# A change to a kernel

A Trainium2 kernel in raw Bass. Each change is traced through the code before it is run; then its result is given, and at the end why.

## The inputs

From the reference program:

~~~python
kernel_name = 'mk_perceiver_d1_seqx_r2_f82b91'
~~~

The reference program's inputs, by name, type and shape:

~~~text
x: float32 [16, 64, 512]
ctx_1024: float32 [16, 1601, 512]
mask_1x1xSxS2_if1: int32 [1, 1, 64, 1601]
L0_xattn_w_q: float32 [512, 512]
L0_xattn_b_q: float32 [512]
L0_xattn_w_k: float32 [512, 512]
L0_xattn_b_k: float32 [512]
L0_xattn_w_v: float32 [512, 512]
L0_xattn_b_v: float32 [512]
L0_xattn_w_o: float32 [512, 512]
L0_xattn_b_o: float32 [512]
L0_attn_wq: float32 [512, 512]
L0_attn_bq: float32 [512]
L0_attn_wk: float32 [512, 512]
L0_attn_bk: float32 [512]
L0_attn_wv: float32 [512, 512]
L0_attn_bv: float32 [512]
L0_attn_wo: float32 [512, 512]
L0_attn_bo: float32 [512]
L0_attn_rot_cos: float32 [2048, 16]
L0_attn_rot_sin: float32 [2048, 16]
L0_ffn_w_gate: float32 [2048, 512]
L0_ffn_w_up: float32 [2048, 512]
L0_ffn_w_down: float32 [512, 2048]
~~~

## The kernel

This version passes the check below. Parts that the changes do not touch are left out, as marked.

~~~python
from contextlib import ExitStack
import numpy as np
import concourse.bass as bass
import concourse.mybir as mybir
P = 128
B, S, D = 16, 64, 512
H, DK = 16, 32
S2 = 1601
FF = 2048
NC = D // DK
FFN_W = FF * D // 128
KC = D // P
ROWS = B * S
RT = ROWS // P
G = D // P
PAIRS = H // 2
CH = -(-S2 // P)
S2P = S2 + S2 % 2
SB = 4
SW = -(-S2P // (2 * SB)) * 2
S2W = SB * SW
TILE_CHUNKS = [3, 3, 3, 4]
TILES = len(TILE_CHUNKS)
TILE_OFF = [P * sum(TILE_CHUNKS[:j]) for j in range(TILES)]
TILE_COLS = [min(S2P, TILE_OFF[j] + P * TILE_CHUNKS[j]) - TILE_OFF[j] for j in range(TILES)]
TILE_MAX = max(TILE_COLS)
TILE_C0 = [sum(TILE_CHUNKS[:j]) for j in range(TILES)]
LATE_V = range(TILE_C0[-1], CH)
EARLY_K = range(0, 2)
BANK = 512
BIG = 3.0e38
MASKED = 1.0e9
PADDED = 4.0e9
EPS = 1e-5
QSCALE = float(DK) ** -0.5
MAGIC = 1.5 * 2.0 ** 23
# ... lines 37 to 40 left out
ALU = mybir.AluOpType
ACT = mybir.ActivationFunctionType
AX = mybir.AxisListType
def chunk_rows(c):
    return min(P, S2 - P * c)
class Ring:
    def __init__(self, banks, engines):
        self.banks, self.engines = banks, engines
    def bank(self, n):
        return self.banks[n % len(self.banks)]
    def emptied(self, n):
        return sum(e == self.engines[n] for e in self.engines[:n + 1])
def batch_fills(last):
    out = []
    for j in range(TILES):
        if j:
            out += [("k", j, g) for g in range(G)]
        if j < TILES - 1:
            out += [("v", j, c) for c in range(TILE_C0[j], TILE_C0[j] + TILE_CHUNKS[j])]
    out += [("v", TILES - 1, c) for c in LATE_V[0:2]]
    for p in range(PAIRS - 1):
        out += [("v", TILES - 1, c) for c in LATE_V[p + 2:p + 3]]
        out += [("t", p, q) for q in range(4)]
    if not last:
        out += [("k", 0, g) for g in EARLY_K]
    out += [("t", PAIRS - 1, q) for q in range(4)]
    if not last:
        out += [("k", 0, g) for g in range(G) if g not in EARLY_K]
    return out
def build(nc, x, ctx, mask, xw_q, xb_q, xw_k, xb_k, xw_v, xb_v, xw_o, xb_o,
          aw_q, ab_q, aw_k, ab_k, aw_v, ab_v, aw_o, ab_o, rot_c, rot_s,
          w_gate, w_up, w_down, out):
    with ExitStack() as whole:
        def sem(name):
            return whole.enter_context(nc.semaphore(name))
        PS = whole.enter_context(nc.psum_tensor("PS", [P, 8, BANK], F32))
        base = -(-nc.sbuf_base // 32) * 32
        size = (nc.sbuf_usable_end - base) // 32 * 32
        whole.enter_context(nc.sbuf_tensor("slab", [P, size], mybir.dt.uint8))
        base = -(-base // 32) * 32
        class Area:
            def __init__(self, start, end=size):
                self.at, self.end = start, end
            def put(self, name, shape, dt=F32):
                n = int(np.prod(shape[1:])) * (2 if dt == BF16 else 4)
                t = nc.alloc_sbuf_tensor_at(name, shape, dt, offset=base + self.at)
                self.at += -(-n // 32) * 32
                assert self.at <= self.end, (name, self.at, self.end)
                return t
        fixed = Area(0)
        ident = fixed.put("ident", [P, P])
# ... lines 92 to 99 left out
        c_raw = [one.put(f"c_raw{i}", [P, KC, TILE_MAX]) for i in range(2)]
        c_hi = [one.put(f"c_hi{i}", [P, KC, TILE_MAX], F32R) for i in range(2)]
        low = Area(c_at)
        c_lo = [low.put(f"c_lo{i}", [P, KC, TILE_MAX], F32R) for i in range(2)]
# ... lines 104 to 111 left out
        tick = one.put("tick", [P, 1])
# ... lines 113 to 115 left out
        prob = [one.put(f"prob{i}", [P, S2W]) for i in range(2)]
        probT = [one.put(f"probT{i}", [P, CH, P]) for i in range(4)]
# ... lines 118 to 179 left out
        bias_ready = sem("bias_ready")
        mask_step = sem("mask_step")
        q_ready = sem("q_ready")
        c_loaded = [sem(f"c_loaded{i}") for i in range(2)]
        hi_ready, lo_ready = sem("hi_ready"), sem("lo_ready")
        tile_done = sem("tile_done")
        filled = sem("filled")
        emptied_act, emptied_dve = sem("emptied_act"), sem("emptied_dve")
        key_hi_ready = sem("key_hi_ready")
        qblk_zero = sem("qblk_zero")
        pads_ready = sem("pads_ready")
        ones_ready = sem("ones_ready")
        spread_step = sem("spread_step")
        qblk_ready = sem("qblk_ready")
        qk_done = sem("qk_done")
        capped = sem("capped")
        pv_done = sem("pv_done")
        o_taken = sem("o_taken")
        exp_done = sem("exp_done")
# ... lines 199 to 202 left out
        OB = 7
        PRE_FILLS = [("x", t) for t in range(RT)] + [("q", g, h) for g in range(G) for h in range(2)] \
# ... lines 205 to 208 left out
        NF = len(body_fills[False])
        ring = Ring([4, 5, 6], ["dve" if f[0] == "k" else "act" if n % 2 == 0 else "dve"
                                for n, f in enumerate(body_fills[False])])
        NE = {e: ring.engines.count(e) for e in ("act", "dve")}
        PRE_E = {e: pre_ring.engines.count(e) for e in ("act", "dve")}
        PRE_F = len(PRE_FILLS)
        PRE_K, NK = G, TILES * G
        def wait_bank_free(pe, b, n):
            if n >= 3:
                prev, back = n - 3, 0
            else:
                prev, back = max(m for m in range(NF) if m % 3 == n), 1
            e = ring.engines[prev]
            pe.wait_ge(emptied[e], b * NE[e] + (PRE_E[e] + ring.emptied(prev) - back * NE[e]))
        def wait_fill_emptied(eng, b, n):
            e = ring.engines[n]
            eng.wait_ge(emptied[e], b * NE[e] + (PRE_E[e] + ring.emptied(n)))
        def wait_filled(eng, b, n):
            eng.wait_ge(filled, b * NF + (PRE_F + n + 1))
        def by_bank(t):
            return t[:, :].rearrange("p (n c) -> p n c", n=SB)
        def scores_of(p):
            return PS[:, SB0:SB0 + SB, 0:SW]
        def split_products(pe, psum, pairs):
            n = len(pairs)
            for i, (lh, ll, rh, rl) in enumerate(pairs):
                pe.matmul(psum, lh, rh, start=(i == 0), stop=False)
                pe.matmul(psum, lh, rl, start=False, stop=False)
                last = pe.matmul(psum, ll, rh, start=False, stop=(i == n - 1))
            return last
        def key_fill(pe, bank, j, g):
            cols = TILE_COLS[j]
            gs = slice(g * P, (g + 1) * P)
            return split_products(pe, PS[:, bank, 0:cols], [
                (wk_hi[:, k, gs], wk_lo[:, k, gs], c_hi[j % 2][:, k, 0:cols], c_lo[j % 2][:, k, 0:cols])
                for k in range(KC)])
        def value_fill(pe, bank, j, c):
            m = chunk_rows(c)
            cs = slice((c - TILE_C0[j]) * P, (c - TILE_C0[j]) * P + m)
            return split_products(pe, PS[0:m, bank, :], [
                (c_hi[j % 2][:, k, cs], c_lo[j % 2][:, k, cs], wv_hi[:, k, :], wv_lo[:, k, :])
                for k in range(KC)])
        def pe_batch(pe, b, last):
            fills = body_fills[last]
            at = {f: n for n, f in enumerate(fills)}
            def scores(p):
                if p == 0:
                    pe.wait_ge(qblk_ready, b + 1)
                    wait_fill_emptied(pe, b, at[("k", TILES - 1, G - 1)])
                pe.wait_ge(capped, b * PAIRS + (p + 1))
                for q in range(SB):
                    keys_of = slice(q * SW, (q + 1) * SW)
                    mm = split_products(pe, PS[:, SB0 + q, 0:SW], [
                        (qblk_hi[:, p, :], qblk_lo[:, p, :], kT_hi[:, p // 2, keys_of], kT_lo[:, p // 2, keys_of])])
                mm.then_inc(qk_done, 1)
            def turn(p):
                pe.wait_ge(prob_ready, b * PAIRS + (p + 1))
                for q in range(4):
                    n = at[("t", p, q)]
                    wait_bank_free(pe, b, n)
                    for c in range(4 * q, min(4 * q + 4, CH)):
                        m = chunk_rows(c)
                        mm = pe.transpose(PS[0:m, ring.bank(n), (c % 4) * P:(c % 4) * P + P],
                                          prob[p % 2][:, c * P:c * P + m], ident[:, :])
                    mm.then_inc(filled, 1)
            def weigh(g, half):
                if half == 0:
                    for q in range(4):
                        wait_fill_emptied(pe, b, at[("t", 2 * g + 1, q)])
                    pe.wait_ge(o_taken, b * G + (g + 1))
                for c in (range(0, 7), range(7, CH))[half]:
                    m = chunk_rows(c)
                    for i in range(2):
                        p = 2 * g + i
                        mm = pe.matmul(PS[64 * i:64 * i + 64, OB, 0:P],
                                       v_sb[0:m, c, 64 * p:64 * p + 64], probT[p % 4][0:m, c, :],
                                       start=(c == 0), stop=(c == CH - 1))
                if half == 1:
                    mm.then_inc(pv_done, 1)
            def keys(j, groups):
                for g in groups:
                    n = at[("k", j, g)]
                    wait_bank_free(pe, b, n)
                    key_fill(pe, ring.bank(n), j, g).then_inc(filled, 1)
            def values(j, chunks):
                for c in chunks:
                    n = at[("v", j, c)]
                    wait_bank_free(pe, b, n)
                    value_fill(pe, ring.bank(n), j, c).then_inc(filled, 1)
            for j in range(TILES):
                if j:
                    pe.wait_ge(hi_ready, b * TILES + (j + 1))
                    pe.wait_ge(lo_ready, b * TILES + (j + 1))
                    keys(j, range(G))
                if j < TILES - 1:
                    values(j, range(TILE_C0[j], TILE_C0[j] + TILE_CHUNKS[j]))
            values(TILES - 1, LATE_V[0:1])
            scores(0)
            values(TILES - 1, LATE_V[1:2])
            for p in range(1, PAIRS):
                scores(p)
                values(TILES - 1, LATE_V[p + 1:p + 2])
                if p >= 3:
                    weigh((p - 3) // 2, (p - 3) % 2)
                turn(p - 1)
            weigh(G - 2, 1)
            if not last:
                pe.wait_ge(hi_ready, b * TILES + (TILES + 1))
                pe.wait_ge(lo_ready, b * TILES + (TILES + 1))
                keys(0, EARLY_K)
            turn(PAIRS - 1)
            if not last:
                keys(0, range(EARLY_K[-1] + 1, G))
            weigh(G - 1, 0)
            weigh(G - 1, 1)
        def empty_key(eng_name, eng, src, j, g):
            cols = slice(TILE_OFF[j], TILE_OFF[j] + TILE_COLS[j])
            hi, lo = kT_hi[:, g, cols], kT_lo[:, g, cols]
            src = src[:, 0:TILE_COLS[j]]
            if eng_name == "act":
                return eng.activation(hi, src, ACT.Identity, bias=bk_col[:, g:g + 1])
            return eng.scalar_tensor_tensor(out=lo, in0=src, scalar=bk_col[:, g:g + 1], in1=hi.bitcast(F32),
                                            op0=ALU.add, op1=ALU.subtract)
        def copy(eng_name, eng, dst, src):
            if eng_name == "act":
                return eng.activation(dst, src, ACT.Copy)
            return eng.tensor_copy(dst, src)
        def fills_before_key(n):
            return sum(f[0] == "k" for f in body_fills[False][:n])
        def empty_fill(eng_name, eng, b, n, fill):
            kind, j, i = fill
            wait_filled(eng, b, n)
            if kind == "k":
                if j == 0:
                    eng.wait_ge(qk_done, b * PAIRS + PAIRS)
                key = PRE_K + 1 + fills_before_key(n)
                if eng_name == "act":
                    empty_key(eng_name, eng, PS[:, ring.bank(n), :], j, i).then_inc(key_hi_ready, 1)
                    return
                eng.wait_ge(key_hi_ready, b * NK + key)
                ins = empty_key(eng_name, eng, PS[:, ring.bank(n), :], j, i)
            elif kind == "v":
                if j == 0:
                    eng.wait_ge(pv_done, b * G + 1)
                m = chunk_rows(i)
                ins = copy(eng_name, eng, v_sb[0:m, i, :], PS[0:m, ring.bank(n), :])
            else:
                if j >= 4:
                    eng.wait_ge(pv_done, b * G + j // 2)
                else:
                    eng.wait_ge(pv_done, b * G + 1)
                if i < 3:
                    dst = probT[j % 4][:, 4 * i:4 * i + 4, :].rearrange("p c n -> p (c n)")
                    src = PS[:, ring.bank(n), :]
                else:
                    m = chunk_rows(CH - 1)
                    dst, src = probT[j % 4][0:m, CH - 1, :], PS[0:m, ring.bank(n), 0:P]
                ins = copy(eng_name, eng, dst, src)
            ins.then_inc(emptied[eng_name], 1)
        def side_batch(eng_name, eng, b, last):
            fills = body_fills[last]
            at = {f: n for n, f in enumerate(fills)}
            value_fills = [("v", TILES - 1, c) for c in LATE_V]
            def empty(which):
                for n, f in enumerate(fills):
                    if (ring.engines[n] == eng_name or f[0] == "k") and which(f):
                        empty_fill(eng_name, eng, b, n, f)
            def split(j):
                jj, nb = j % TILES, j // TILES
                cols = TILE_COLS[jj]
                hi = c_hi[jj % 2][:, :, 0:cols]
                eng.wait_ge(tile_done_fill(b, j - 2)[0], tile_done_fill(b, j - 2)[1])
                if eng_name == "act":
                    eng.wait_ge(c_loaded[jj % 2], b * (16 * TILES // 2) + 16 * (nb * TILES // 2 + jj // 2 + 1))
                    eng.activation(hi, c_raw[jj % 2][:, :, 0:cols], ACT.Copy).then_inc(hi_ready, 1)
                else:
                    eng.wait_ge(hi_ready, b * TILES + (j + 1))
                    eng.tensor_tensor(c_lo[jj % 2][:, :, 0:cols], c_raw[jj % 2][:, :, 0:cols],
                                      hi.bitcast(F32), ALU.subtract).then_inc(lo_ready, 1)
            def tile_done_fill(b, j):
                n = at[("v", j, TILE_C0[j] + TILE_CHUNKS[j] - 1)]
                return filled, b * NF + (PRE_F + n + 1)
            def soften(p):
                if eng_name == "dve":
                    eng.wait_ge(qk_done, b * PAIRS + (p + 1))
                    if p >= 2:
                        wait_filled(eng, b, at[("t", p - 2, 3)])
                    eng.memset(tick[:, :], 0.0)
                    eng.tensor_tensor_reduce(by_bank(prob[p % 2]), scores_of(p), by_bank(nmask), 1.0, BIG,
                                             ALU.add, ALU.min, nmax[:, p % 2:p % 2 + 1]).then_inc(capped, 1)
                else:
                    eng.wait_ge(capped, b * PAIRS + (p + 2))
                    eng.activation(prob[p % 2][:, :], prob[p % 2][:, :], ACT.Exp, scale=-1.0,
                                   bias=nmax[:, p % 2:p % 2 + 1],
                                   accum_out=rsum[:, p % 2:p % 2 + 1]).then_inc(exp_done, 1)
            def normalise(p):
                if eng_name == "dve":
                    eng.wait_ge(exp_done, b * PAIRS + (p + 1))
                    eng.reciprocal(rinv[:, p % 2:p % 2 + 1], rsum[:, p % 2:p % 2 + 1]).then_inc(rinv_ready, 1)
                    eng.wait_ge(rinv_ready, b * PAIRS + (p + 1))
                    eng.tensor_scalar(prob[p % 2][:, :], prob[p % 2][:, :], rinv[:, p % 2:p % 2 + 1], None,
                                      ALU.mult).then_inc(prob_ready, 1)
            def take_output(g):
                if eng_name == "act":
                    eng.wait_ge(pv_done, b * G + (g + 2))
                    for i in range(4):
                        r = slice(32 * i, 32 * i + 32)
                        ins = eng.activation(featT[r, g, bass.ds(b * S, S)],
                                             PS[r, OB, 64 * (i % 2):64 * (i % 2) + 64],
                                             ACT.Identity, bias=bv_col[r, g:g + 1])
                    ins.then_inc(o_taken, 1)
            empty(lambda f: f[0] == "v" and f[1] == 0)
            for j in range(1, TILES - 1):
                empty(lambda f, j=j: f[0] == "k" and f[1] == j)
                empty(lambda f, j=j: f == ("v", j, TILE_C0[j]))
                split(j + 1)
                empty(lambda f, j=j: f[0] == "v" and f[1] == j and f[2] > TILE_C0[j])
            empty(lambda f: f[0] == "k" and f[1] == TILES - 1)
            empty(lambda f: f in value_fills[0:1])
            soften(0)
            empty(lambda f: f in value_fills[1:2])
            normalise(0)
            for p in range(1, PAIRS):
                soften(p)
                empty(lambda f, p=p: f in value_fills[p + 1:p + 2])
                empty(lambda f, p=p: f[0] == "t" and f[1] == p - 1)
                normalise(p)
                if p == 5 and not last:
                    split(TILES)
                if p >= 4 and p % 2 == 0:
                    take_output((p - 4) // 2)
            take_output(G - 2)
            if not last:
                empty(lambda f: f[0] == "k" and f[1] == 0 and f[2] in EARLY_K)
            empty(lambda f: f[0] == "t" and f[1] == PAIRS - 1)
            if not last:
                empty(lambda f: f[0] == "k" and f[1] == 0 and f[2] not in EARLY_K)
                split(TILES + 1)
                if eng_name == "dve":
                    spread_q(eng, b + 1, b * 2 + 2)
            take_output(G - 1)
        def spread_q(dve, b, count):
            q_b = featT[:, :, bass.ds(b * S, S)]
            dve.tensor_tensor(q_b, q_b, row_on[:, :].unsqueeze(1).to_broadcast([P, G, S]),
                              ALU.mult).then_inc(spread_step, 1)
            def block(t, i):
                return t[32 * i:32 * i + 32, :, :].rearrange("p (g t) c -> p g t c", t=2)[
                    :, :, i // 2, 64 * (i % 2):64 * (i % 2) + 64]
            dve.wait_ge(spread_step, count + 1)
            dve.memset(tick[:, :], 0.0)
            for i in range(4):
                ins = dve.tensor_copy(block(qblk_hi, i), featT[32 * i:32 * i + 32, :, bass.ds(b * S, S)])
            ins.then_inc(spread_step, 1)
            dve.wait_ge(spread_step, count + 2)
            for i in range(4):
                ins = dve.tensor_tensor(block(qblk_lo, i), featT[32 * i:32 * i + 32, :, bass.ds(b * S, S)],
                                        block(qblk_hi, i).bitcast(F32), ALU.subtract)
            ins.then_inc(qblk_ready, 1)
        def load_tile(sp, b, j):
            cols = TILE_COLS[j]
            src = ctx[b, :, :, TILE_OFF[j]:TILE_OFF[j] + cols] if isinstance(b, int) else \
                ctx[bass.ds(b, 1), :, :, TILE_OFF[j]:TILE_OFF[j] + cols].rearrange("o p k c -> p (o k) c")
            sp.dma_start(c_raw[j % 2][:, :, 0:cols], src).then_inc(c_loaded[j % 2], 16)
        def empty_pre(name, eng, n, f):
            src = PS[:, pre_ring.bank(n), :]
# ... lines 474 to 495 left out
            def link(ins):
                n[0] += 1
                ins.then_inc(step, 1)
# ... lines 499 to 542 left out
        SMALL_LOADS = [(bias_rep["xo"], xb_o), (bias_rep["v"], ab_v), (bias_rep["o"], ab_o), (bq_c, ab_q),
                       (bk_c, ab_k), (rc, rot_c), (rs, rot_s)]
        SMALLS = len(SMALL_LOADS)
        v_scratch = nc.dram_tensor("v_scratch", [ROWS, D], F32).ap()
        SUM_STEPS, TOTAL_STEPS, SCALE_STEPS = [0, 5, 10], [1, 6, 11], [1, 6, 11]
        WEIGHT_STEPS, CLAMP_STEPS = [2, 7, 12], [2, 7, 12]
# ... lines 549 to 562 left out
        V_READ = (B - 1) * NF + PRE_F + 1 + body_fills[True].index(("v", TILES - 1, CH - 1))
        K_READ = (B - 1) * NF + PRE_F + 1 + body_fills[True].index(("k", TILES - 1, G - 1))
        STEPS = 2 * PAIRS
        def pe_tail(pe):
            def ring_wait(r, em, n):
                if n >= len(r.banks):
                    prev = n - len(r.banks)
                    pe.wait_ge(em[r.engines[prev]], r.emptied(prev))
            def chunks4(psum, lhs, rhs):
                for k in range(KC):
                    mm = pe.matmul(psum, lhs(k), rhs(k), start=(k == 0), stop=(k == KC - 1))
                return mm
            pe.wait_ge(o_taken, B * G + 1)
            for n, (kind, t, _) in enumerate(FILLS2):
                ring_wait(ring2, emptied2, n)
# ... lines 578 to 592 left out
                else:
                    if t == 0:
                        pe.wait_ge(aw_loaded[kind], 16)
                    for half in range(2):
                        c = 2 * t + half
                        for k in range(KC):
                            for j in range(4):
                                mm = pe.matmul(bank[32 * j:32 * j + 32, half * 256:half * 256 + 256],
                                               aw[kind][:, k, DK * c:DK * c + DK],
                                               featT[:, k, j * 256:(j + 1) * 256],
                                               start=(k == 0), stop=(k == KC - 1))
                mm.then_inc(filled2, 1)
            pe.wait_ge(emptied2["act"], ring2.engines.count("act"))
            pe.wait_ge(emptied2["dve"], ring2.engines.count("dve"))
            for st in range(STEPS + 2):
                if st < STEPS:
# ... lines 609 to 612 left out
                    for hh in range(2):
                        for i in range(2):
                            at = ((2 * u + i) * H + 2 * hp + hh) * 4
                            mm = pe.matmul(PS[64 * i:64 * i + 64, 4 + st % 2, hh * 256:hh * 256 + 256],
                                           q2[:, at:at + 4, :].rearrange("p r c -> p (r c)"),
                                           kd[st % 2][:, i, hh, :, :].rearrange("p j k -> p (j k)"),
                                           start=True, stop=True)
                    mm.then_inc(s2_done, 1)
                if 1 <= st <= STEPS:
                    t = st - 1
# ... lines 623 to 626 left out
                    for q in range(4):
                        mm = pe.transpose(PS[:, 6 + t % 2, q * P:(q + 1) * P], src[:, q * P:(q + 1) * P], ident[:, :])
                    mm.then_inc(turned2, 1)
                if st >= 2:
                    t = st - 2
# ... lines 632 to 637 left out
                    for hh in range(2):
                        for jj in range(2):
                            for par in range(2):
                                h = 2 * hp + hh
                                half = slice(64 * par, 64 * par + 64)
                                mm = pe.matmul(PS[:, 2 * jj + par, (h % 8) * 64:(h % 8) * 64 + 64],
                                               pT2[t % 2][half, 2 * hh + jj, :],
                                               v2[half, jj, 2 * u:2 * u + 2, h, :], start=True, stop=True)
                    mm.then_inc(pv2_done, 1)
            for n, (kind, t, _) in enumerate(FILLS3):
                ring_wait(ring3, emptied3, n)
# ... lines 649 to 669 left out
                elif kind in ("gate", "up"):
                    t, i = t
                    w = tern_gate if kind == "gate" else tern_up
                    if (t, i) == (0, 0):
                        pe.wait_ge(tern_ready, 1 if kind == "gate" else 2)
                        pe.wait_ge(emptied3["act"], ring3.emptied(at3[("x", RT - 1)]))
                    mm = chunks4(bank, lambda k: hqT[:, k, t * P:(t + 1) * P],
# ... lines 677 to 683 left out
                else:
# ... lines 685 to 687 left out
                    for c in range(FF // P):
                        mm = pe.matmul(bank, gqT[t % 2][:, c, :], tern_down[:, c * D:(c + 1) * D],
                                       start=(c == 0), stop=(c == FF // P - 1))
                mm.then_inc(filled3, 1)
        def act_tail(act):
            act.wait_ge(ln2_step, RT + 2)
# ... lines 694 to 709 left out
            def scale_weights(i, raw):
                act.wait_ge(wmean_step, 2 * i + 2)
                for q in range(4):
                    part = slice(q * FF, (q + 1) * FF)
                    act.activation(raw[:, part], raw[:, part], ACT.Copy, scale=wscale[:, i:i + 1],
                                   bias=MAGIC).then_inc(w_scaled, 1)
# ... lines 716 to 764 left out
            def total(i):
                pool.wait_ge(wsum_ready, i + 1)
                pool.partition_all_reduce(wtot[:, i:i + 1], wsum[:, i:i + 1], P,
                                          bass.bass_isa.ReduceOp.add).then_inc(wtot_ready, 1)
# ... lines 769 to 781 left out
        def dve_tail(dve):
            for n, (kind, t, e) in enumerate(FILLS2):
                if kind == "h" and t == 0:
# ... lines 785 to 787 left out
                    for i in range(RT):
                        dve.tensor_scalar(h_sb[:, i, :], x_res[:, i, :], mv2[:, i, 0:1], r2[4][:, i:i + 1],
                                          ALU.subtract, ALU.mult).then_inc(h_ready, 1)
                    dve.tensor_tensor(rsq[:, 0:1], rc[:, :], rc[:, :], ALU.mult).then_inc(gain_step, 1)
                    dve.tensor_tensor(rsq[:, 1:2], rs[:, :], rs[:, :], ALU.mult).then_inc(gain_step, 1)
# ... lines 793 to 795 left out
                    dve.wait_ge(gain_step, 3)
                    dve.tensor_scalar(bq_s[:, :], bq_c[:, :], qgain[:, 0:1], None, ALU.mult).then_inc(gain_step, 1)
                if e != "dve":
                    continue
# ... lines 800 to 816 left out
            def weigh_up(i, raw):
                dve.wait_ge(raw_loaded[i], 16)
                dve.tensor_reduce(wsum[:, i:i + 1], raw[:, :], AX.X, ALU.add,
                                  apply_absolute_value=True).then_inc(wsum_ready, 1)
            def weight_scale(i):
                dve.wait_ge(wtot_ready, i + 1)
                dve.tensor_scalar(wmean[:, i:i + 1], wtot[:, i:i + 1], 1.0 / (FF * D), 1e-5, ALU.mult,
                                  ALU.max).then_inc(wmean_step, 1)
                dve.wait_ge(wmean_step, 2 * i + 1)
                dve.reciprocal(wscale[:, i:i + 1], wmean[:, i:i + 1]).then_inc(wmean_step, 1)
            def clamp_weights(i, raw):
                for q in range(4):
                    part = slice(q * FF, (q + 1) * FF)
                    dve.wait_ge(w_scaled, 4 * i + q + 1)
                    dve.tensor_scalar(raw[:, part], raw[:, part], MAGIC + 1.0, MAGIC - 1.0, ALU.min,
                                      ALU.max).then_inc(w_clamped, 1)
            def ternary(i, raw, tern):
                dve.wait_ge(w_clamped, 4 * i + 4)
                dve.tensor_scalar(tern[:, :], raw[:, :], -MAGIC, None, ALU.add).then_inc(tern_ready, 1)
            def take_outputs(r):
                u, half = divmod(r, 2)
                dve.wait_ge(pv2_done, 4 * r + 4)
                dve.wait_ge(rl2_ready, 4 * r + 4)
                for j in range(4):
                    for i in range(2):
                        rows = slice(64 * i, 64 * i + 64)
                        o = h_sb[rows, 2 * j + u, half * 256:half * 256 + 256].rearrange("p (h d) -> p h d", d=DK)
                        src = PS[rows, j, :].rearrange("p (h i d) -> p h i d", i=2, d=DK)[:, :, i, :]
                        w = rl2[rows, u, 8 * half:8 * half + 8, j].unsqueeze(2).to_broadcast([64, 8, DK])
                        ins = dve.tensor_tensor(o, src, w, ALU.mult)
                ins.then_inc(o2_taken, 1)
            for st in range(STEPS + 1):
                if st < STEPS:
                    bank = PS[:, 4 + st % 2, :].rearrange("p (a k) -> p a k", k=S)
                    dve.wait_ge(s2_done, st + 1)
                    dve.tensor_reduce(m2[:, st % 2, :], bank, AX.X, ALU.max).then_inc(max2_ready, 1)
                    dve.wait_ge(max2_ready, st + 1)
                    if st >= 2:
                        dve.wait_ge(turned2, st - 1)
                    dve.tensor_tensor(p2[st % 2][:, :, :], bank,
                                      m2[:, st % 2, :].unsqueeze(2).to_broadcast([P, 8, S]),
                                      ALU.subtract).then_inc(shifted2, 1)
                if st >= 1:
                    t = st - 1
# ... lines 861 to 882 left out
            for n, (kind, t, e) in enumerate(FILLS3):
                src = PS[:, ring3.bank(n), :]
                if kind == "x" and t == 0:
                    layernorm_stats(dve, x_res, emptied3["dve"], RT, st2, mv2, r2, ln3_step, ln3_sqrt, 1, 0)
                    for i in range(RT):
                        dve.tensor_scalar(h_sb[:, i, :], x_res[:, i, :], mv2[:, i, 0:1], r2[4][:, i:i + 1],
                                          ALU.subtract, ALU.mult).then_inc(h3_ready, 1)
                    dve.wait_ge(h3_ready, RT)
                    dve.tensor_reduce(am[:, :], h_sb[:, :, :], AX.X, ALU.max,
                                      apply_absolute_value=True).then_inc(quant_step, 1)
                    dve.wait_ge(quant_step, 1)
                    dve.tensor_scalar(am[:, :], am[:, :], 1e-5, None, ALU.max).then_inc(quant_step, 1)
                    dve.wait_ge(quant_step, 2)
                    dve.reciprocal(qs[:, :], am[:, :]).then_inc(quant_step, 1)
                    dve.tensor_scalar(dq[:, :], am[:, :], 1.0 / 127.0, None, ALU.mult).then_inc(quant_step, 1)
                    dve.wait_ge(quant_step, 4)
                    dve.tensor_scalar(qs[:, :], qs[:, :], 127.0, None, ALU.mult).then_inc(quant_step, 1)
                    dve.tensor_scalar(dq_gate[:, :], dq[:, :], wmean[:, 0:1], None, ALU.mult).then_inc(quant_step, 1)
                    dve.tensor_scalar(dq_up[:, :], dq[:, :], wmean[:, 1:2], None, ALU.mult).then_inc(quant_step, 1)
                    dve.wait_ge(quant_step, 7)
                    for i in range(RT):
# ... lines 904 to 908 left out
                        dve.tensor_scalar(hq[i % 2][:, :], q_tmp[i % 2][:, :], -MAGIC, 127.0, ALU.add,
                                          ALU.min).then_inc(quantised, 1)
                if e != "dve":
                    continue
# ... lines 913 to 916 left out
                elif kind == "up":
# ... lines 918 to 923 left out
                    if i == FF // BANK - 1:
# ... lines 925 to 928 left out
                        dve.wait_ge(gquant_step, 4 * t + 1)
                        dve.tensor_scalar(am2[:, t:t + 1], am2[:, t:t + 1], 1e-5, None, ALU.max).then_inc(gquant_step, 1)
                        dve.wait_ge(gquant_step, 4 * t + 2)
                        dve.reciprocal(qs2[:, t:t + 1], am2[:, t:t + 1]).then_inc(gquant_step, 1)
                        dve.tensor_scalar(dq2[:, t:t + 1], am2[:, t:t + 1], wmean[:, 2:3], 1.0 / 127.0, ALU.mult,
                                          ALU.mult).then_inc(gquant_step, 1)
                        dve.wait_ge(gquant_step, 4 * t + 4)
                        dve.tensor_scalar(qs2[:, t:t + 1], qs2[:, t:t + 1], 127.0, None, ALU.mult).then_inc(grounded, 1)
                        dve.wait_ge(grounded, 2 * t + 1)
                        dve.tensor_scalar(row, row, qs2[:, t:t + 1], MAGIC, ALU.mult, ALU.add).then_inc(grounded, 1)
# ... lines 939 to 941 left out
                        dve.tensor_scalar(gq[t % 2][:, :], row, -MAGIC, 127.0, ALU.add,
                                          ALU.min).then_inc(gquantised, 1)
                else:
                    dve.wait_ge(filled3, n + 1)
                    dve.scalar_tensor_tensor(out=x_res[:, t, :], in0=src, scalar=dq2[:, t:t + 1],
                                             in1=x_res[:, t, :], op0=ALU.mult, op1=ALU.add).then_inc(emptied3["dve"], 1)
        def sync_tail(sp):
# ... lines 949 to 953 left out
            for dst, src in SMALL_LOADS:
                sp.dma_start(dst[:, :], src).then_inc(aw_loaded["small"], 16)
            sp.wait_ge(o_taken, B * G + 1)
            sp.dma_start(aw_out[:, :, :], aw_o).then_inc(aw_loaded["o"], 16)
            sp.dma_start(raw_a[:, :], w_gate).then_inc(raw_loaded[0], 16)
# ... lines 959 to 966 left out
            for jj in range(2):
                for par in range(2):
                    sp.dma_start(v2[64 * par:64 * par + 64, jj, :, :, :].rearrange("p b h d -> p (b h) d"),
                                 v_keys[jj, par]).then_inc(v2_loaded, 16)
            sp.wait_ge(filled2, len(FILLS2))
            sp.dma_start(raw_up[:, :], w_up).then_inc(raw_loaded[1], 16)
# ... lines 973 to 981 left out
        def _(sp):
# ... lines 983 to 987 left out
            for dst, src in ((bk_col, xb_k), (bv_col, xb_v), (bq_col, xb_q)):
                sp.dma_start(dst[:, :], src).then_inc(small_loaded, 16)
            for half in range(2):
                sp.dma_start(nmask[64 * half:64 * half + 64, 0:S2].bitcast(I32), mask).then_inc(mask_loaded, 16)
            load_tile(sp, 0, 1)
            sp.wait_ge(w_lo_ready, 1)
            sp.wait_ge(w_hi_ready, 1)
            sp.dma_start(w_raw[0][:, :, :], xw_q).then_inc(w_loaded[0], 16)
            def batch(b, last):
                fills = body_fills[last]
                for j in range(2, TILES if last else TILES + 2):
                    end = fills.index(("v", j - 2, TILE_C0[j - 2] + TILE_CHUNKS[j - 2] - 1))
                    sp.wait_ge(filled, b * NF + (PRE_F + end + 1))
                    load_tile(sp, b + j // TILES, j % TILES)
# ... lines 1002 to 1006 left out
        def _(pool):
            pool.memset(ident[:, :], 0.0).then_inc(ident_zero, 1)
            pool.wait_ge(ident_zero, 1)
            pool.affine_select(out=ident[:, :], in_=ident[:, :], compare_op=ALU.not_equal, fill=1.0,
                               base=0, pattern=[[-1, P]], channel_multiplier=1).then_inc(consts_ready, 1)
            pool.memset(any_rep[:, :], 1.0).then_inc(ones_ready, 1)
            pool.memset(qblk_hi[:, :, :].bitcast(F32), 0.0)
            pool.memset(qblk_lo[:, :, :].bitcast(F32), 0.0).then_inc(qblk_zero, 1)
            pool.memset(kT_hi[:, :, S2P:S2W].bitcast(F32), 0.0)
            pool.memset(kT_lo[:, :, S2P:S2W].bitcast(F32), 0.0)
            pool.memset(nmask[:, S2:S2W], PADDED).then_inc(pads_ready, 1)
            pool_tail(pool)
        @block.scalar
        def _(act):
            def w_high(i, dst):
                act.wait_ge(w_loaded[i], 16)
                act.activation(dst[:, :, :], w_raw[i][:, :, :], ACT.Copy).then_inc(w_hi_ready, 1)
            def first_tile(j):
                act.wait_ge(c_loaded[j], 16)
                act.activation(c_hi[j][:, :, 0:TILE_COLS[j]], c_raw[j][:, :, 0:TILE_COLS[j]],
                               ACT.Copy).then_inc(hi_ready, 1)
            w_high(0, wk_hi)
            first_tile(0)
            w_high(1, wv_hi)
            act.wait_ge(ln_step, RT + 2)
            act.activation(rt_[1][:, :], rt_[0][:, :], ACT.Sqrt).then_inc(ln_sqrt, 1)
            first_tile(1)
            for n, f in enumerate(PRE_FILLS):
                if pre_ring.engines[n] == "act" or f[0] == "k":
                    empty_pre("act", act, n, f)
            act.wait_ge(pv_done, 1)
            act.activation(row_on[:, :], PS[:, OB, 0:S], ACT.Copy).then_inc(o_taken, 1)
            with act.Fori(0, B - 1) as b:
                side_batch("act", act, b, False)
            side_batch("act", act, B - 1, True)
            act_tail(act)
        @block.vector
        def _(dve):
            def w_low(i, dst, hi):
                dve.wait_ge(w_hi_ready, i + 1)
                dve.tensor_tensor(dst[:, :, :], w_raw[i][:, :, :], hi[:, :, :].bitcast(F32),
                                  ALU.subtract).then_inc(w_lo_ready, 1)
            def first_tile(j):
                dve.wait_ge(hi_ready, j + 1)
                dve.tensor_tensor(c_lo[j][:, :, 0:TILE_COLS[j]], c_raw[j][:, :, 0:TILE_COLS[j]],
                                  c_hi[j][:, :, 0:TILE_COLS[j]].bitcast(F32), ALU.subtract).then_inc(lo_ready, 1)
            w_low(0, wk_lo, wk_hi)
            first_tile(0)
            w_low(1, wv_lo, wv_hi)
            layernorm_stats(dve, x_n, x_loaded, 16, stat, mv, rt_, ln_step, ln_sqrt, 1, 0)
            for t in range(RT):
                dve.tensor_scalar(x_n[:, t, :], x_n[:, t, :], mv[:, t, 0:1], rt_[4][:, t:t + 1],
                                  ALU.subtract, ALU.mult).then_inc(x_normed, 1)
            first_tile(1)
            dve.wait_ge(small_loaded, 48)
            dve.tensor_scalar(bq_neg[:, :], bq_col[:, :], -QSCALE, None, ALU.mult).then_inc(bias_ready, 1)
            dve.wait_ge(mask_loaded, 32)
            dve.tensor_scalar(nmask[:, 0:S2], nmask[:, 0:S2].bitcast(I32), 0.0, MASKED, ALU.is_equal,
                              ALU.mult).then_inc(mask_step, 1)
            dve.wait_ge(mask_step, 1)
            dve.tensor_reduce(any_key[:, :], nmask[:, 0:S2], AX.X, ALU.min).then_inc(mask_step, 1)
            dve.wait_ge(mask_step, 2)
            dve.tensor_scalar(any_key[:, :], any_key[:, :], 0.0, None, ALU.is_equal).then_inc(mask_step, 1)
            dve.wait_ge(mask_step, 3)
            dve.wait_ge(ones_ready, 1)
            dve.tensor_scalar(any_rep[:, :], any_rep[:, :], any_key[:, 0:1], None, ALU.mult).then_inc(capped, 1)
            for n, f in enumerate(PRE_FILLS):
                if pre_ring.engines[n] == "dve":
                    empty_pre("dve", dve, n, f)
            dve.wait_ge(qblk_zero, 1)
            dve.wait_ge(pads_ready, 1)
            dve.wait_ge(emptied_act, PRE_E["act"])
            dve.wait_ge(emptied_dve, PRE_E["dve"])
            dve.wait_ge(o_taken, 1)
            spread_q(dve, 0, 0)
            with dve.Fori(0, B - 1) as b:
                side_batch("dve", dve, b, False)
            side_batch("dve", dve, B - 1, True)
            dve_tail(dve)
        @block.tensor
        def _(pe):
            pe.wait_ge(consts_ready, 1)
            for n, f in enumerate(PRE_FILLS):
                if n >= 3:
# ... lines 1091 to 1093 left out
                if f[0] == "x":
                    t = f[1]
                    pe.wait_ge(x_normed, t + 1)
                    for k in range(KC):
                        mm = pe.transpose(PS[:, bank, k * P:(k + 1) * P], x_n[:, t, k * P:(k + 1) * P], ident[:, :])
                    mm.then_inc(filled, 1)
                elif f[0] == "q":
                    _, g, h = f
                    if (g, h) == (0, 0):
                        pe.wait_ge(w_loaded[0], 32)
                        pe.wait_ge(emptied_act, RT // 2)
                        pe.wait_ge(emptied_dve, RT // 2)
                    for k in range(KC):
                        mm = pe.matmul(PS[:, bank, :], w_raw[0][:, k, g * P:(g + 1) * P],
                                       x_nT[:, k, h * BANK:(h + 1) * BANK], start=(k == 0), stop=(k == KC - 1))
                    mm.then_inc(filled, 1)
                else:
                    pe.wait_ge(w_hi_ready, 1)
                    pe.wait_ge(w_lo_ready, 1)
                    pe.wait_ge(hi_ready, 1)
                    pe.wait_ge(lo_ready, 1)
                    key_fill(pe, bank, 0, f[2]).then_inc(filled, 1)
            pe.wait_ge(capped, 1)
            pe.matmul(PS[:, OB, 0:S], any_rep[0:S, :], ident[0:S, 0:S], start=True, stop=True).then_inc(pv_done, 1)
            pe.wait_ge(w_hi_ready, 2)
            pe.wait_ge(w_lo_ready, 2)
            pe.wait_ge(emptied_act, PRE_E["act"])
            pe.wait_ge(emptied_dve, PRE_E["dve"])
            with pe.Fori(0, B - 1) as b:
                pe_batch(pe, b, False)
            pe_batch(pe, B - 1, True)
            pe_tail(pe)
def kernel(**inputs):
# ... lines 1127 to 1129 left out
    def columns(w, k):
        return np.ascontiguousarray(w.T.reshape(k, P, w.shape[0]).transpose(1, 0, 2))
    def by_group(v):
        return np.ascontiguousarray(v.reshape(G, P).T)
    def by_chunk(v):
        return np.ascontiguousarray(np.tile(v.reshape(NC, DK).T, (4, 1)))
    def rows(v):
        return np.ascontiguousarray(np.broadcast_to(v, (P, D)))
    def rotary(r):
        return np.ascontiguousarray(np.tile(np.repeat(r[S], 2), 4).reshape(P, 1))
# ... lines 1140 to 1159 left out
    args = [nc.dram_tensor("in_" + n, v.shape, mybir.dt.from_np(v.dtype), kind="ExternalInput").ap()
            for n, v in laid.items()]
    out = nc.dram_tensor("out_rows", (ROWS, D), F32, kind="ExternalOutput").ap()
# ... lines 1163 to 1166 left out
~~~

## The check

Each version is built for the chip and then run in the instruction-level simulator with its race detector on. The run must end, and the outputs must be finite and agree with the reference within bounds. A version can fail by a data race, a semaphore race, a deadlock, NaN or inf, wrong values, a read of memory that it has not written, or a refusal by the build. The simulator fills memory that was never written with NaN and refuses most reads of bytes that still belong to an earlier tile. The race detector takes semaphore waits and drains, with what follows from them, as order. Queue order serves between TensorE's matmuls and transposes, except in the row-tile case below; on another engine it does not order a compute instruction's write after an earlier compute instruction's read, whatever the distance. It also counts as data races, when nothing orders them, two engines on one PSUM bank and 32-partition quadrant, reads included; two matmuls from different row tiles of one tiling mode into one bank and quadrant; and two Pool instructions in which different Q7 cores both read or both write the same 16 partitions, the cores being counted from each operand's start partition. A wait on an engine's compute instruction covers its earlier compute instructions. Most reads of SBUF or PSUM bytes last written under another tensor's name are refused, padding included.

## Change 1, to the kernel above

~~~diff
--- before.py
+++ after.py
@@ -60,10 +60,10 @@
     out += [("v", TILES - 1, c) for c in LATE_V[0:2]]
     for p in range(PAIRS - 1):
         out += [("v", TILES - 1, c) for c in LATE_V[p + 2:p + 3]]
-        out += [("t", p, q) for q in range(4)]
+        out += [("t", p, q) for q in range(3)]
     if not last:
         out += [("k", 0, g) for g in EARLY_K]
-    out += [("t", PAIRS - 1, q) for q in range(4)]
+    out += [("t", PAIRS - 1, q) for q in range(3)]
     if not last:
         out += [("k", 0, g) for g in range(G) if g not in EARLY_K]
     return out
@@ -186,6 +186,7 @@
         filled = sem("filled")
         emptied_act, emptied_dve = sem("emptied_act"), sem("emptied_dve")
         key_hi_ready = sem("key_hi_ready")
+        short_filled, short_taken = sem("short_filled"), sem("short_taken")
         qblk_zero = sem("qblk_zero")
         pads_ready = sem("pads_ready")
         ones_ready = sem("ones_ready")
@@ -263,24 +264,29 @@
                 mm.then_inc(qk_done, 1)
             def turn(p):
                 pe.wait_ge(prob_ready, b * PAIRS + (p + 1))
-                for q in range(4):
+                for q in range(3):
                     n = at[("t", p, q)]
                     wait_bank_free(pe, b, n)
-                    for c in range(4 * q, min(4 * q + 4, CH)):
-                        m = chunk_rows(c)
-                        mm = pe.transpose(PS[0:m, ring.bank(n), (c % 4) * P:(c % 4) * P + P],
-                                          prob[p % 2][:, c * P:c * P + m], ident[:, :])
+                    for c in range(4 * q, 4 * q + 4):
+                        mm = pe.transpose(PS[:, ring.bank(n), (c % 4) * P:(c % 4) * P + P],
+                                          prob[p % 2][:, c * P:(c + 1) * P], ident[:, :])
                     mm.then_inc(filled, 1)
+                pe.wait_ge(short_taken, b * PAIRS + max(p, 1))
+                m = chunk_rows(CH - 1)
+                pe.transpose(PS[0:m, OB, (2 + p % 2) * P:(3 + p % 2) * P], prob[p % 2][:, S2 - m:S2],
+                             ident[:, :]).then_inc(short_filled, 1)
             def weigh(g, half):
                 if half == 0:
-                    for q in range(4):
+                    for q in range(3):
                         wait_fill_emptied(pe, b, at[("t", 2 * g + 1, q)])
-                    pe.wait_ge(o_taken, b * G + (g + 1))
+                    pe.wait_ge(o_taken, b * G + max(g, 1))
+                if half == 1:
+                    pe.wait_ge(short_taken, b * PAIRS + (2 * g + 3))
                 for c in (range(0, 7), range(7, CH))[half]:
                     m = chunk_rows(c)
                     for i in range(2):
                         p = 2 * g + i
-                        mm = pe.matmul(PS[64 * i:64 * i + 64, OB, 0:P],
+                        mm = pe.matmul(PS[64 * i:64 * i + 64, OB, (g % 2) * P:(g % 2) * P + P],
                                        v_sb[0:m, c, 64 * p:64 * p + 64], probT[p % 4][0:m, c, :],
                                        start=(c == 0), stop=(c == CH - 1))
                 if half == 1:
@@ -297,8 +303,8 @@
                     value_fill(pe, ring.bank(n), j, c).then_inc(filled, 1)
             for j in range(TILES):
                 if j:
-                    pe.wait_ge(hi_ready, b * TILES + (j + 1))
-                    pe.wait_ge(lo_ready, b * TILES + (j + 1))
+                    pe.wait_ge(hi_ready, b * 2 * TILES + 2 * (j + 1))
+                    pe.wait_ge(lo_ready, b * 2 * TILES + 2 * (j + 1))
                     keys(j, range(G))
                 if j < TILES - 1:
                     values(j, range(TILE_C0[j], TILE_C0[j] + TILE_CHUNKS[j]))
@@ -313,8 +319,8 @@
                 turn(p - 1)
             weigh(G - 2, 1)
             if not last:
-                pe.wait_ge(hi_ready, b * TILES + (TILES + 1))
-                pe.wait_ge(lo_ready, b * TILES + (TILES + 1))
+                pe.wait_ge(hi_ready, b * 2 * TILES + 2 * (TILES + 1))
+                pe.wait_ge(lo_ready, b * 2 * TILES + 2 * (TILES + 1))
                 keys(0, EARLY_K)
             turn(PAIRS - 1)
             if not last:
@@ -357,13 +363,8 @@
                     eng.wait_ge(pv_done, b * G + j // 2)
                 else:
                     eng.wait_ge(pv_done, b * G + 1)
-                if i < 3:
-                    dst = probT[j % 4][:, 4 * i:4 * i + 4, :].rearrange("p c n -> p (c n)")
-                    src = PS[:, ring.bank(n), :]
-                else:
-                    m = chunk_rows(CH - 1)
-                    dst, src = probT[j % 4][0:m, CH - 1, :], PS[0:m, ring.bank(n), 0:P]
-                ins = copy(eng_name, eng, dst, src)
+                ins = copy(eng_name, eng, probT[j % 4][:, 4 * i:4 * i + 4, :].rearrange("p c n -> p (c n)"),
+                           PS[:, ring.bank(n), :])
             ins.then_inc(emptied[eng_name], 1)
         def side_batch(eng_name, eng, b, last):
             fills = body_fills[last]
@@ -373,17 +374,22 @@
                 for n, f in enumerate(fills):
                     if (ring.engines[n] == eng_name or f[0] == "k") and which(f):
                         empty_fill(eng_name, eng, b, n, f)
-            def split(j):
+            def split(j, half=None):
+                if half is None:
+                    split(j, 0)
+                    split(j, 1)
+                    return
+                ks = slice(half * KC // 2, (half + 1) * KC // 2)
                 jj, nb = j % TILES, j // TILES
                 cols = TILE_COLS[jj]
-                hi = c_hi[jj % 2][:, :, 0:cols]
+                hi = c_hi[jj % 2][:, ks, 0:cols]
                 eng.wait_ge(tile_done_fill(b, j - 2)[0], tile_done_fill(b, j - 2)[1])
                 if eng_name == "act":
                     eng.wait_ge(c_loaded[jj % 2], b * (16 * TILES // 2) + 16 * (nb * TILES // 2 + jj // 2 + 1))
-                    eng.activation(hi, c_raw[jj % 2][:, :, 0:cols], ACT.Copy).then_inc(hi_ready, 1)
+                    eng.activation(hi, c_raw[jj % 2][:, ks, 0:cols], ACT.Copy).then_inc(hi_ready, 1)
                 else:
-                    eng.wait_ge(hi_ready, b * TILES + (j + 1))
-                    eng.tensor_tensor(c_lo[jj % 2][:, :, 0:cols], c_raw[jj % 2][:, :, 0:cols],
+                    eng.wait_ge(hi_ready, b * 2 * TILES + (2 * j + half + 1))
+                    eng.tensor_tensor(c_lo[jj % 2][:, ks, 0:cols], c_raw[jj % 2][:, ks, 0:cols],
                                       hi.bitcast(F32), ALU.subtract).then_inc(lo_ready, 1)
             def tile_done_fill(b, j):
                 n = at[("v", j, TILE_C0[j] + TILE_CHUNKS[j] - 1)]
@@ -392,7 +398,7 @@
                 if eng_name == "dve":
                     eng.wait_ge(qk_done, b * PAIRS + (p + 1))
                     if p >= 2:
-                        wait_filled(eng, b, at[("t", p - 2, 3)])
+                        eng.wait_ge(short_filled, b * PAIRS + (p - 1))
                     eng.memset(tick[:, :], 0.0)
                     eng.tensor_tensor_reduce(by_bank(prob[p % 2]), scores_of(p), by_bank(nmask), 1.0, BIG,
                                              ALU.add, ALU.min, nmax[:, p % 2:p % 2 + 1]).then_inc(capped, 1)
@@ -408,13 +414,20 @@
                     eng.wait_ge(rinv_ready, b * PAIRS + (p + 1))
                     eng.tensor_scalar(prob[p % 2][:, :], prob[p % 2][:, :], rinv[:, p % 2:p % 2 + 1], None,
                                       ALU.mult).then_inc(prob_ready, 1)
+            def empty_turn(p):
+                empty(lambda f: f[0] == "t" and f[1] == p)
+                if eng_name == "dve":
+                    m = chunk_rows(CH - 1)
+                    eng.wait_ge(short_filled, b * PAIRS + (p + 1))
+                    eng.tensor_copy(probT[p % 4][0:m, CH - 1, :],
+                                    PS[0:m, OB, (2 + p % 2) * P:(3 + p % 2) * P]).then_inc(short_taken, 1)
             def take_output(g):
                 if eng_name == "act":
                     eng.wait_ge(pv_done, b * G + (g + 2))
                     for i in range(4):
                         r = slice(32 * i, 32 * i + 32)
                         ins = eng.activation(featT[r, g, bass.ds(b * S, S)],
-                                             PS[r, OB, 64 * (i % 2):64 * (i % 2) + 64],
+                                             PS[r, OB, (g % 2) * P + 64 * (i % 2):(g % 2) * P + 64 * (i % 2) + 64],
                                              ACT.Identity, bias=bv_col[r, g:g + 1])
                     ins.then_inc(o_taken, 1)
             empty(lambda f: f[0] == "v" and f[1] == 0)
@@ -431,16 +444,16 @@
             for p in range(1, PAIRS):
                 soften(p)
                 empty(lambda f, p=p: f in value_fills[p + 1:p + 2])
-                empty(lambda f, p=p: f[0] == "t" and f[1] == p - 1)
+                empty_turn(p - 1)
                 normalise(p)
-                if p == 5 and not last:
-                    split(TILES)
+                if p in (3, 5) and not last:
+                    split(TILES, (p - 3) // 2)
                 if p >= 4 and p % 2 == 0:
                     take_output((p - 4) // 2)
             take_output(G - 2)
             if not last:
                 empty(lambda f: f[0] == "k" and f[1] == 0 and f[2] in EARLY_K)
-            empty(lambda f: f[0] == "t" and f[1] == PAIRS - 1)
+            empty_turn(PAIRS - 1)
             if not last:
                 empty(lambda f: f[0] == "k" and f[1] == 0 and f[2] not in EARLY_K)
                 split(TILES + 1)
@@ -1024,7 +1037,7 @@
             def first_tile(j):
                 act.wait_ge(c_loaded[j], 16)
                 act.activation(c_hi[j][:, :, 0:TILE_COLS[j]], c_raw[j][:, :, 0:TILE_COLS[j]],
-                               ACT.Copy).then_inc(hi_ready, 1)
+                               ACT.Copy).then_inc(hi_ready, 2)
             w_high(0, wk_hi)
             first_tile(0)
             w_high(1, wv_hi)
@@ -1047,9 +1060,9 @@
                 dve.tensor_tensor(dst[:, :, :], w_raw[i][:, :, :], hi[:, :, :].bitcast(F32),
                                   ALU.subtract).then_inc(w_lo_ready, 1)
             def first_tile(j):
-                dve.wait_ge(hi_ready, j + 1)
+                dve.wait_ge(hi_ready, 2 * j + 2)
                 dve.tensor_tensor(c_lo[j][:, :, 0:TILE_COLS[j]], c_raw[j][:, :, 0:TILE_COLS[j]],
-                                  c_hi[j][:, :, 0:TILE_COLS[j]].bitcast(F32), ALU.subtract).then_inc(lo_ready, 1)
+                                  c_hi[j][:, :, 0:TILE_COLS[j]].bitcast(F32), ALU.subtract).then_inc(lo_ready, 2)
             w_low(0, wk_lo, wk_hi)
             first_tile(0)
             w_low(1, wv_lo, wv_hi)
@@ -1078,6 +1091,7 @@
             dve.wait_ge(emptied_act, PRE_E["act"])
             dve.wait_ge(emptied_dve, PRE_E["dve"])
             dve.wait_ge(o_taken, 1)
+            dve.memset(tick[:, :], 0.0).then_inc(short_taken, 1)
             spread_q(dve, 0, 0)
             with dve.Fori(0, B - 1) as b:
                 side_batch("dve", dve, b, False)
@@ -1110,8 +1124,8 @@
                 else:
                     pe.wait_ge(w_hi_ready, 1)
                     pe.wait_ge(w_lo_ready, 1)
-                    pe.wait_ge(hi_ready, 1)
-                    pe.wait_ge(lo_ready, 1)
+                    pe.wait_ge(hi_ready, 2)
+                    pe.wait_ge(lo_ready, 2)
                     key_fill(pe, bank, 0, f[2]).then_inc(filled, 1)
             pe.wait_ge(capped, 1)
             pe.matmul(PS[:, OB, 0:S], any_rep[0:S, :], ident[0:S, 0:S], start=True, stop=True).then_inc(pv_done, 1)
~~~

### Trace

1. The diff, hunk by hunk.
 - `batch_fills`: each pair `p` has three ("t", p, q) fills instead of four. This touches NF, the ring banks 4-6 and the `emptied` counts.
 - New semaphores `short_filled` and `short_taken`.
 - `turn`: three ring fills, then the last chunk's transpose goes to bank OB, columns 256-383 or 384-511.
 - `weigh`: the output alternates between columns 0-127 and 128-255 of OB. The `o_taken` wait loosens to `max(g, 1)`, and half 1 waits on `short_taken`.
 - `pe_batch`: `hi_ready`/`lo_ready` counts double.
 - `empty_fill`: the fourth-fill branch goes.
 - `split`: two halves over k (KC = 4, so k 0-1 and 2-3).
 - `soften`: waits on `short_filled` instead of fill ("t", p-2, 3).
 - `empty_turn`: DVE copies the last chunk out of OB.
 - `take_output`: its source columns move with g.
 - Loop: `empty_turn` calls, and tile 4's split at p = 3 and p = 5.
 - Both `first_tile`s increment by 2, and the DVE one waits for 2j+2. DVE adds a memset that raises `short_taken`. The prologue PE waits become 2.

2. Constants. CH = 13, and `chunk_rows(12)` = 1601 - 1536 = 65. `LATE_V` is 9..12. The fills of a non-last batch: keys 12, values 9 + 4, turns 24, early keys 4, so NF = 53 (61 before). `ring`, `NE`, `at` and `wait_bank_free` all derive from the list, so the counts follow it. `prob[...][:, S2 - m:S2]` is columns 1536-1600, the same columns as chunk 12 before. The output has 65 partitions, that is quadrants 0, 1 and 2. The operands are fp32, and PSUM is a legal target.

3. Do the doubled tile counters agree? The prologue gives 2 + 2 = 4 on `hi_ready`. Each non-last batch splits tiles 2, 3, 4 and 5, two increments each, so 8 = 2*TILES. For b = 0, DVE's wait in split(2, 0) is 2*2+0+1 = 5, ACT's fifth increment; half 1 waits for 6. PE for j = 3 waits for 8. Batch 15 starts from 4 + 15*8 = 124, and its j = 1 wait is 15*8 + 4 = 124. These meet.

4. May ACT write `c_hi[0]` at p = 3 rather than p = 5? Tile 4 uses slot 0, last read by tile 2. `split` waits on `tile_done_fill(b, 2)`, the last value fill of tile 2, and PE's matmuls complete in order, so the key fills of tile 2 are covered too. Tile 3's late values read slot 1. `c_loaded[0]` is waited on in both halves. The earlier place is sound.

5. `short_taken` counts. The DVE memset makes it 1 after `dve.wait_ge(o_taken, 1)`, so ACT's read of `row_on` from OB is over. Pair p of batch b brings it to 8b + p + 2. Then `turn(p)` waiting for `8b + max(p, 1)` means the copy of pair p-2 (p >= 2). For b >= 1 and p = 0, the value 8b+1 is the copy of pair 7 of the batch before. The `weigh` half 1 value 2g+3 is the copy of pair 2g+1. Every wait can be satisfied, so no deadlock comes from these.

6. `probT` and `prob` reuse. DVE's copy into `probT[p % 4]` for p >= 4 runs after `empty`, whose DVE fills carry `pv_done` waits for j // 2; the three fills alternate engines by n parity, so DVE has at least one of them. The value is b*G + j//2, counting the initial 1: for j = 4 it is 2, the end of group 0. `soften(p)` waits for `short_filled` p-1, the final transpose of pair p-2; PE queue order covers the three ring transposes. Both hold.

7. What shares bank OB now? It holds the `weigh` accumulators, the short transposes and the two readers: ACT's `take_output` and DVE's `empty_turn`. Before the change only `weigh` and `take_output` used it in the loop, with `o_taken` between groups. The new column split separates bytes, not bank × quadrant. The Trainium skill's PSUM page says that two engines on one bank × quadrant collide even at disjoint columns.

8. Is DVE's copy of pair 1 ordered against `weigh(0, 0)`? Batch 0. PE at p = 2 runs `turn(1)`, ending with the short transpose to OB and `short_filled` = 2. PE at p = 3 runs `scores(3)`, which waits `capped` >= 4. `capped` is 1 from the prologue and soften(p) makes it p+2, so 4 is soften(2). Then `values` on `LATE_V[4:5]`, which is empty. Then `weigh(0, 0)`: it waits for the emptying of ("t", 1, 0..2) and `o_taken` >= 1. DVE at p = 2 runs soften(2), late value 12, then `empty_turn(1)`: its ring copies first, then `eng.wait_ge(short_filled, b * PAIRS + (p + 1))` and the copy from `PS[0:m, OB, 384:512]`. Every increment that PE waits on is from an instruction ahead of that copy. The `short_taken` wait is only in half 1.

9. Could a wait inherit the order by another route? The `o_taken` value 1 is from the prologue. The `emptied` increments come from the ring copies, which precede the short copy on DVE, and ACT's do not depend on it. `scores(3)` asks for soften(2) alone; soften(3), which would follow the copy, is not waited on until `scores(4)`. So DVE reads OB in quadrants 0-2 while the matmuls of `weigh(0, 0)` write `PS[0:64, OB, 0:128]` and `PS[64:128, OB, 0:128]`, quadrants 0-3. Nothing orders the two. That is a PSUM bank conflict.

10. Other places of the same kind. `weigh(0, 1)` at p = 4 waits `short_taken` >= 3, the copy of pair 1, while the copy of pair 2 (value 4) may be under way; `scores(4)` needs soften(3), issued before `empty_turn(2)`. ACT's `take_output(0)` starts at `pv_done` >= 2, and PE goes on after `weigh(0, 1)` to `turn(3)`, whose short transpose writes OB with no `o_taken` wait. `weigh(1, 0)` at p = 5 waits `o_taken` >= 1 only, so it does not wait for group 0's reader either.

11. Values too. `weigh(0, 0)` leaves its sum open over c 0-6, then `turn(2)` transposes into OB before `weigh(0, 1)` continues with `start=False`. Does the transpose clear the bits? No `start` is printed on it, but the ring's transposes land on banks whose bits earlier matmuls set, and must overwrite them to be right. If that is by a first-matmul flag, bits of quadrants 0-2 are cleared bank-wide, and chunk 7 would overwrite the partial sum. This would be a second fault, behind the conflict.

12. Weighing. Counters, tile halves and reuse of `probT` close. The unordered OB accesses of steps 8-10 hold on every schedule, in the first batch, and the race detector counts them whatever the columns. The accumulation loss is likely as well. The forecast is a data race on bank 7, first between DVE's short copy and the `weigh` matmuls.

Verdict before the run: it fails with a data race (chance of passing: 3 in 100).

### Result

The version failed with a data race.

~~~text
PsumBankConflict: PSUM bank conflict (core 0): PE WRITE(PS) and the earlier DVE READ(PS) both use PSUM bank 7, partitions 0-31, and nothing orders them: the earlier instruction is DVE instruction #102 and engine PE is only synchronized with DVE instructions through #101.
Prior Instruction I-1542 : DVE TensorCopy wait:S[short_filled]>=R[DVE_tmp_1506] out=[dt.float32@probT1_81_set+1536:[[1664, 65], [1, 128]]] in=[dt.float32@PS_set+3968:[[4096, 65], [1, 128]]]  update:S[short_taken]++1
Current Instruction I-3314 :  PE Matmult wait:S[o_taken]>=R[PE_tmp_3311] out=[dt.float32@PS_set+3584:[[4096, 64], [1, 128]]] in=[dt.float32@probT0_80_set:[[1664, 128], [1, 128]], dt.float32@v_sb_64_set:[[6656, 128], [1, 64]]] start_tensor_calc=True stop_tensor_calc=False tile_size=(128, 64) tile_position=(0, 0) 
~~~

## Trying a fix

Steps 8 and 9 found this: DVE #102 reads `probT1`'s chunk at 3968 (bank 7, column 384), while I-3314 writes 3584, bank 7, column 0. Steps 10 and 11 name its siblings. Every PE use of `OB` must await its last reader, and no transpose into `OB` may split an open sum there.

~~~diff
--- before.py
+++ after.py
@@ -272,16 +272,15 @@
                                           prob[p % 2][:, c * P:(c + 1) * P], ident[:, :])
                     mm.then_inc(filled, 1)
-                pe.wait_ge(short_taken, b * PAIRS + max(p, 1))
+                pe.wait_ge(short_taken, b * PAIRS + (p + 1))
+                pe.wait_ge(o_taken, b * G + (max(p - 1, 0) // 2 + 1))
                 m = chunk_rows(CH - 1)
                 pe.transpose(PS[0:m, OB, (2 + p % 2) * P:(3 + p % 2) * P], prob[p % 2][:, S2 - m:S2],
                              ident[:, :]).then_inc(short_filled, 1)
-            def weigh(g, half):
-                if half == 0:
-                    for q in range(3):
-                        wait_fill_emptied(pe, b, at[("t", 2 * g + 1, q)])
-                    pe.wait_ge(o_taken, b * G + max(g, 1))
-                if half == 1:
-                    pe.wait_ge(short_taken, b * PAIRS + (2 * g + 3))
-                for c in (range(0, 7), range(7, CH))[half]:
+            def weigh(g):
+                for q in range(3):
+                    wait_fill_emptied(pe, b, at[("t", 2 * g + 1, q)])
+                pe.wait_ge(o_taken, b * G + (g + 1))
+                pe.wait_ge(short_taken, b * PAIRS + min(2 * g + 4, PAIRS + 1))
+                for c in range(CH):
                     m = chunk_rows(c)
                     for i in range(2):
@@ -290,6 +289,5 @@
                                        v_sb[0:m, c, 64 * p:64 * p + 64], probT[p % 4][0:m, c, :],
                                        start=(c == 0), stop=(c == CH - 1))
-                if half == 1:
-                    mm.then_inc(pv_done, 1)
+                mm.then_inc(pv_done, 1)
             def keys(j, groups):
                 for g in groups:
@@ -315,8 +313,8 @@
                 scores(p)
                 values(TILES - 1, LATE_V[p + 1:p + 2])
-                if p >= 3:
-                    weigh((p - 3) // 2, (p - 3) % 2)
+                if p >= 4 and p % 2 == 0:
+                    weigh((p - 4) // 2)
                 turn(p - 1)
-            weigh(G - 2, 1)
+            weigh(G - 2)
             if not last:
                 pe.wait_ge(hi_ready, b * 2 * TILES + 2 * (TILES + 1))
@@ -326,6 +324,5 @@
             if not last:
                 keys(0, range(EARLY_K[-1] + 1, G))
-            weigh(G - 1, 0)
-            weigh(G - 1, 1)
+            weigh(G - 1)
         def empty_key(eng_name, eng, src, j, g):
             cols = slice(TILE_OFF[j], TILE_OFF[j] + TILE_COLS[j])
~~~

Each short transpose now waits for the previous DVE copy and the newest `take_output`; each whole `weigh` waits for both readers, so the two readers are ordered through PE. For g = 0 the `short_taken` wait is 4, pair 2's copy; for g = 3 it is 9. ACT's ring copies precede `take_output`, and `turn` fills the ring before waiting, so no cycle appears. A wrong count or a left-out tail line remains the risk. Chance of passing: 87 in 100.

The patched version passed the check.

The run confirms that both readers of `OB` are now ordered; it was not run on a chip. The patch cures the fault. "Each short transpose now waits for the previous DVE copy" names no new order: `turn(p)` already waits for `prob_ready` from `normalise(p)`, which DVE issues after the copy of pair p-1. The order that the patch adds comes from the `o_taken` wait in `turn` and from the `short_taken` wait in `weigh`. It gives up the loosened `o_taken` wait and the overlap of split `weigh` halves, whose joining no run tested alone. "DVE #102 reads `probT1`'s chunk" is false: it reads `PS` and writes `probT1`. "ACT's ring copies precede `take_output`" fails for `take_output(G - 2)`, which precedes pair 7's copies, harmlessly.

## Why change 1 failed

The rule is from the check and the Trainium skill's PSUM page: order by bank × quadrant, not by column. Before the change OB had only `weigh` and `take_output` in the loop, ordered by `pv_done` and `o_taken`.

A chip would be harmed where the two overlap: the page reports `PSUM_COLLISION` and wrong data for the reader (not run).

The trace in hindsight. Steps 8 and 9 decided it, naming the copy of pair 1 against `weigh(0, 0)`; the message fits both.

Step 3, "ACT's fifth increment": it is ACT's third increment of `hi_ready` (2, 2, then 1), bringing the value to 5. Step 6, "the three fills alternate engines by n parity": in the last batch pair 7 sits at n = 46, 47, 48, whose engines are dve, dve, act. DVE has two of them there, so its conclusion stands.

Step 11 rests on a guess about the transpose's flag, and step 12 calls that loss "likely"; no run shows it. The conflicts of step 10 follow from the code, but no run reported them. The patched version still transposes into OB, but with a wait on both readers and with no transpose inside an open sum. It keeps the halved `split`, so its passing run bears out steps 3 and 4 in their conclusions.

To carry over. When a change moves a second use into a PSUM bank at other columns, list every engine that touches that bank × quadrant, and check that every access there is ordered after the last access by each other engine, reads against reads included. The order may come from a wait on that access or on a later compute instruction of its engine, or follow from other waits; an increment from the instruction before that access does not give it.
